# A change to a kernel

A Trainium2 kernel in raw Bass. Each change is traced through the code before it is run; then its result is given, and at the end why.

## The inputs

From the reference program:

~~~python
kernel_name = 'mk_lm_tower_d1_tok_ids768_r4_c4c8c2'
~~~

The reference program's inputs, by name, type and shape:

~~~text
x: int32 [4, 512]
L0_tok_weight: float32 [50257, 192]
L0_attn_qkv_weight: float32 [576, 192]
L0_attn_qkv_bias: float32 [576]
L0_attn_proj_weight: float32 [192, 192]
L0_attn_proj_bias: float32 [192]
L0_ffn_in_weight: float32 [768, 192]
L0_ffn_in_bias: float32 [768]
L0_ffn_out_weight: float32 [768, 192]
~~~

## The kernel

This version passes the check below. Parts that the changes do not touch are left out, as marked.

~~~python
from contextlib import ExitStack
import concourse.bass as bass
from concourse import mybir
F32 = mybir.dt.float32
F32R = mybir.dt.float32r
BF16 = mybir.dt.bfloat16
I32 = mybir.dt.int32
U32 = mybir.dt.uint32
ALU = mybir.AluOpType
ACT = mybir.ActivationFunctionType
AX = mybir.AxisListType
P = 128
HEADS = 12
# ... lines 14 to 17 left out
HPU = 4
TILE_COLS = 32
PARTS = 3
PRODUCTS = 7
# ... lines 22 to 26 left out
def decoder_layer(nc, x, emb, qkv_w, qkv_b, proj_w, proj_b, ffn_w1, ffn_b1, ffn_w2, out):
    BATCH, SEQ = x.shape
    C = emb.shape[1]
    F = ffn_w1.shape[0]
    HD = C // HEADS
    SCALE = float(HD) ** -0.5
    CH = C // 2
    CB = C - P
    WIDE = P + 2 * CB
    TT = SEQ // P
    NT = BATCH * TT
    GROUPS = HEADS // HPU
    STACK = PRODUCTS * HD
    ROWS = STACK + PARTS
    KT = TT
    FT = F // P
    UNIT_CH = HPU * HD
    UNITS = BATCH * GROUPS
    BLOCKS = (((0, 0), (0, 1)), ((1, 0), (1, 1)), ((0, 2), (1, 2)))
    QKT = len(BLOCKS)
    qk_parts = nc.dram_tensor("qk_parts", [BATCH, QKT, PARTS, P, SEQ], BF16, kind="Internal").ap()
    out_t = out.rearrange("b (p t) c -> b p t c", p=P)
    with ExitStack() as ctx:
        def sb(name, shape, dt=F32):
            return ctx.enter_context(nc.sbuf_tensor(name, shape, dt))
        def sem(name):
            return ctx.enter_context(nc.semaphore(name))
        ps = ctx.enter_context(nc.psum_tensor("ps", [P, 8, 512], F32))
        ids = sb("ids", [P, NT], I32)
        h = sb("h", [P, NT, C])
        z = sb("z", [P, 2, TT, WIDE])
        stats = sb("stats", [P, NT, 6])
        mv = sb("mv", [P, NT, 2])
        rstd = sb("rstd", [P, NT])
# ... lines 61 to 66 stand in the diff
        def borrow(kt, at, *shape):
            room = prob[:, kt:kt + 2, :, :].rearrange("p k h n -> p (k h n)")
            return room[:, at:at + shape[0] * shape[1]].rearrange("p (a b) -> p a b", a=shape[0])
        wq_nat = borrow(0, 0, QKT, WIDE)
        w1_nat = borrow(0, QKT * WIDE, FT, WIDE)
        wv_nat = borrow(0, (QKT + FT) * WIDE, 2, WIDE)[0:CH]
        wp_nat = borrow(0, (QKT + FT + 2) * WIDE, 2, WIDE)[0:CH]
        qk32, rest = borrow(2, 0, QKT, SEQ), borrow(2, QKT * SEQ, QKT, SEQ)
        qkvT = [sb(f"qkvT_{n}", [P, 2, 3 * C], F32R) for n in ("hi", "lo")]
        projT = [sb(f"projT_{n}", [P, 2, C], F32R) for n in ("hi", "lo")]
        w1T = [sb(f"w1T_{n}", [P, 2, F], F32R) for n in ("hi", "lo")]
        w2 = sb("w2", [P, FT, C])
        w2s = [sb(f"w2_{n}", [P, FT, C], F32R) for n in ("hi", "lo")]
        vbias = sb("vbias", [P, C])
        pbias = sb("pbias", [P, C])
        X = [[sb(f"X{i}_{n}", [P, SEQ], F32R) for n in ("hi", "lo", "both")] for i in range(2)]
        b1 = sb("b1", [P, FT])
        qkb = sb("qkb", [P, QKT])
        qkb_s = sb("qkb_s", [P, QKT])
        qk_scale = sb("qk_scale", [P, QKT])
        xT = sb("xT", [P, 2, BATCH * SEQ])
# ... lines 88 to 98 left out
        cs = sb("cs", [P, 2])
        inv = sb("inv", [P, 2])
        parts = sb("parts", [P, 2, QKT, PARTS, SEQ], BF16)
        room = parts[:, :, :, :, :].rearrange("p a b c n -> p (a b c n)").bitcast(F32)
        a_cur = room[:, 0:TT * WIDE].rearrange("p (t c) -> p t c", t=TT)
        hid32 = room[:, TT * WIDE:TT * WIDE + 2 * SEQ].rearrange("p (m n) -> p m n", m=2)
        v_all = sb("v_all", [P, BATCH, KT, C])
# ... lines 106 to 111 stand in the diff
        mrows = sb("mrows", [PARTS * HPU, SEQ], BF16)
        o_sb = z[:, 1, 0:2, :].rearrange("p t c -> p (t c)")
        rden = sb("rden", [P, TT, HPU])
        hid = [sb(f"hid_{n}", [P, FT, SEQ], F32R) for n in ("hi", "lo")]
        newton = sb("newton", [P, 3, NT])
        ids_in = sem("ids_in")
        gathered = [sem(f"gathered{b}") for b in range(BATCH)]
        wq_in, wp_in, w1_in, small_in, w2_in = (sem(n) for n in ("wq_in", "wp_in", "w1_in", "small_in", "w2_in"))
        consts = sem("consts")
        stats_done, aggr_done, rstd_steps, z_done = (sem(n) for n in ("stats_done", "aggr_done", "rstd_steps", "z_done"))
        root_done, wv_in = sem("root_done"), sem("wv_in")
# ... lines 123 to 128 stand in the diff
        qkb_ready = sem("qkb_ready")
        x_hi_done, x_lo_done, qk_mm, qk_taken, v_mm, v_taken = (sem(n) for n in ("x_hi_done", "x_lo_done", "qk_mm", "qk_taken", "v_mm", "v_taken"))
        hi_done, rest_done, mid_done, lo_done = (sem(n) for n in ("hi_done", "rest_done", "mid_done", "lo_done"))
        stored = [[sem(f"stored{i}_{j}") for j in range(QKT)] for i in range(2)]
        qk_in = [sem(f"qk_in{g}") for g in range(GROUPS)]
        m_in = [sem(f"m_in{g}") for g in range(GROUPS)]
        vu_ready = sem("vu_ready")
        a_mm, a_read = sem("a_mm"), sem("a_read")
        m_parts, m_turned, m_taken = (sem(n) for n in ("m_parts", "m_turned", "m_taken"))
        b_mm, p_ready = sem("b_mm"), sem("p_ready")
        pv_done = sem("pv_done")
        o_taken, o_turned, rden_ready, attn_ready = (sem(n) for n in ("o_taken", "o_turned", "rden_ready", "attn_ready"))
        a_copied, a_turned, aT_hi, aT_lo, proj_mm, h1_ready = (sem(n) for n in ("a_copied", "a_turned", "aT_hi", "aT_lo", "proj_mm", "h1_ready"))
        stats2, aggr2, eps2, rstd2, z2_done, z_turned, zT_hi, zT_lo = (sem(n) for n in ("stats2", "aggr2", "eps2", "rstd2", "z2_done", "z_turned", "zT_hi", "zT_lo"))
        f1_mm, gelu_done, hid_hi, hid_lo, f2_mm, y_ready, y_out = (sem(n) for n in ("f1_mm", "gelu_done", "hid_hi", "hid_lo", "f2_mm", "y_ready", "y_out"))
        def nat(tile, rows, j, c):
            return tile[0:rows, j, c * P:(c + 1) * P]
        weight_jobs = [(wq_in, 96, [(nat(wq_nat, P, j, c), j * P) for j in range(QKT)], qkvT, c, 0) for c in range(2)]
        weight_jobs += [(wv_in, 16, [(nat(wv_nat, CH, j, c), c * C + j * CH) for c in range(2) for j in range(2)],
                         qkvT, None, 2 * C)]
        weight_jobs += [(wp_in, 16, [(nat(wp_nat, CH, j, c), c * C + j * CH) for c in range(2) for j in range(2)],
                         projT, None, 0)]
        weight_jobs += [(w1_in, 16, [(nat(w1_nat, P, 3 * k + j, c), j * P) for j in range(3)], w1T, c, 3 * k * P)
                        for c in range(2) for k in range(2)]
        JOB_COLS = 3 * P
        def job_views(n):
            _, _, _, dst, c, col = weight_jobs[n]
            bank = ps[:, 4 + n % 4, 0:JOB_COLS]
            if c is None:
# ... lines 158 to 163 stand in the diff
        M_DMAS = 16 * PARTS
        EARLY = ((0,) * (QKT + TT), (0,) * (QKT + TT), (0, 0, 0, 0, 0, 1, 1), (3, 3, 3, 2, 2, 2, 2))
        def wait_apart(engine, semaphore, value):
            engine.wait_ge(semaphore, value)
            engine.sem_inc(passed, 1)
        passed = sem("passed")
        block = ctx.enter_context(nc.Block())
        @block.sync
        def _(sp):
            sp.dma_start(ids[:, :].rearrange("p (b t) -> p b t", t=TT), x.rearrange("b (p t) -> p b t", t=TT)).then_inc(ids_in, 16)
            for tile, halves in enumerate(BLOCKS):
                for half, (side, g) in enumerate(halves):
                    row = side * C + g * UNIT_CH
                    sp.dma_start(wq_nat[half * UNIT_CH:(half + 1) * UNIT_CH, tile, 0:C],
                                 qkv_w[row:row + UNIT_CH, :].rearrange("(h d) c -> d h c", d=HD)).then_inc(wq_in, 16)
            sp.dma_start(wv_nat[:, :, 0:C], qkv_w[2 * C:3 * C, :].rearrange("(j p) c -> p j c", p=CH)).then_inc(wv_in, 16)
            sp.dma_start(wp_nat[:, :, 0:C], proj_w.rearrange("(j p) c -> p j c", p=CH)).then_inc(wp_in, 16)
            sp.dma_start(w1_nat[:, :, 0:C], ffn_w1.rearrange("(j p) c -> p j c", p=P)).then_inc(w1_in, 16)
            for tile, halves in enumerate(BLOCKS):
                for half, (side, g) in enumerate(halves):
                    row = side * C + g * UNIT_CH
                    sp.dma_start(qkb[half * UNIT_CH:(half + 1) * UNIT_CH, tile:tile + 1],
                                 qkv_b[row:row + UNIT_CH].rearrange("(h d o) -> d h o", d=HD, o=1),
                                 allow_slow_non_contiguous=True).then_inc(small_in, 16)
            sp.dma_start(vbias[:, :], qkv_b[2 * C:3 * C].rearrange("(a c) -> a c", a=1).broadcast_to([P, C])).then_inc(small_in, 16)
# ... lines 189 to 194 stand in the diff
                    sp.dma_start(qk_parts[b, tile].rearrange("n r s -> r n s"), parts[:, b % 2, tile, :, :]).then_inc(stored[b % 2][tile], 16)
            def load_unit(b, g):
                for to, side, (n, count, first, step) in [(QS[g], 0, run) for run in Q_RUNS] + [(KS[g], 1, run) for run in K_RUNS]:
                    tile, half = next((i, j) for i in range(QKT) for j in range(2) if BLOCKS[i][j] == (side, g))
                    rows = slice(half * UNIT_CH, (half + 1) * UNIT_CH)
                    last = first + (count if step else 1)
                    piece = qk_parts[bass.ds(b, 1), tile, first:last, rows, :].rearrange(
# ... lines 202 to 208 stand in the diff
            store_parts(0, (2,))
            store_parts(1)
            load_unit(0, 1)
            store_parts(2)
            sp.wait_ge(stored[0][2], 16)
            load_unit(0, 2)
            store_parts(3)
            for tile in range(QKT):
                for buffer in stored:
                    sp.wait_ge(buffer[tile], 16 * BATCH // 2)
            with sp.Fori(1, BATCH) as b:
                for g in range(GROUPS):
                    sp.wait_ge(b_mm, PAIRS * KT * (GROUPS * (b - 1) + g + 1))
                    load_unit(b, g)
            with sp.Fori(0, BATCH) as b:
                sp.wait_ge(y_ready, 2 + 2 * b + 2)
                sp.dma_start(out_t[bass.ds(b, 1), :, :, :].rearrange("o p t c -> p (o t) c"),
                             h[:, bass.ds(TT * b, TT), :]).then_inc(y_out, 16)
            sp.wait_ge(y_out, 16 * BATCH)
        @block.gpsimd
        def _(gp):
            gp.wait_ge(ids_in, 16)
            def gather(b):
                for t in range(b * TT, (b + 1) * TT):
                    gp.indirect_dma_start(
# ... lines 234 to 237 left out
            gp.memset(ident[:, :], 0.0).then_inc(consts, 1)
            gp.memset(ident16[:, :], 0.0).then_inc(consts, 1)
            gp.wait_ge(consts, 2)
            for m in (ident, ident16):
                gp.affine_select(out=m[:, :], in_=m[:, :], compare_op=ALU.not_equal, fill=1.0,
                                 base=0, pattern=[[-1, P]], channel_multiplier=1).then_inc(consts, 1)
# ... lines 244 to 249 stand in the diff
            gp.wait_ge(xmax_ready, 1)
            gp.tensor_tensor(xpow[:, :], xmax[:, :], powers[:, 0, :], ALU.pow).then_inc(xpow_ready, 1)
            for n in range(QKT * BATCH):
                b, tile = n // QKT, n % QKT
                gp.wait_ge(mid_done, n + 1)
                gp.tensor_tensor(parts[:, b % 2, tile, 2, :], rest[:, tile, :], parts[:, b % 2, tile, 1, :], ALU.subtract).then_inc(lo_done, 1)
            def copy_v(b, g):
                chs = slice(g * UNIT_CH, (g + 1) * UNIT_CH)
                gp.tensor_tensor(
                    VU[g][:, :, :, 0:HD],
                    v_all[:, bass.ds(b, 1), :, chs].rearrange("p o t (h c) -> p (o t) h c", c=HD),
# ... lines 261 to 267 stand in the diff
            gp.tensor_tensor(h[:, :, :], h[:, :, :], pbias[:, :].unsqueeze(1).broadcast_to([P, NT, C]),
                             ALU.add).then_inc(bias_added, 1)
            gp.wait_ge(w2_in, 16)
            gp.tensor_copy(w2s[0][:, :, :], w2[:, :, :]).then_inc(w2_hi_done, 1)
            gp.wait_ge(w2_hi_done, 1)
            gp.tensor_tensor(w2s[1][:, :, :], w2[:, :, :], w2s[0][:, :, :].bitcast(F32), ALU.subtract).then_inc(w2_lo_done, 1)
            with gp.Fori(1, BATCH) as b:
                for g in range(GROUPS):
                    gp.wait_ge(pv_done, KT + KT * (GROUPS * (b - 1) + g + 1))
                    copy_v(b, g)
            def rstd_of(b):
                wait_apart(gp, aggr2, TT * b + TT)
                gp.tensor_scalar(rstd[:, 0:TT], mv[:, 0:TT, 1], EPS, None, ALU.add).then_inc(eps2, 1)
                gp.wait_ge(eps2, b + 1)
                gp.tensor_tensor(rstd[:, 0:TT], rstd[:, 0:TT], minus_half[:, 0:TT], ALU.pow).then_inc(rstd2, 1)
            def copy_attn(b):
                gp.wait_ge(attn_ready, 1 + GROUPS * (b + 1))
                if not (isinstance(b, int) and b == 0):
                    gp.wait_ge(a_turned, 2 * b)
                rows = attn[:, bass.ds(GROUPS * b, GROUPS), :, :].rearrange("p g t c -> p t g c")
                gp.tensor_copy(a_cur[:, :, 0:P].rearrange("p t (g c) -> p t g c", g=2),
# ... lines 289 to 323 stand in the diff
                for c, to in ((0, X[b % 2][0]), (1, X[b % 2][2])):
                    act.activation(to[:, :], xT[:, c, b * SEQ:(b + 1) * SEQ], ACT.Copy,
                                   scale=inv[:, c:c + 1]).then_inc(x_hi_done, 1)
            def max_rows(b, g, first=False):
                act.wait_ge(m_turned, GROUPS * b + g + 1)
                if not first:
                    before = (b, g - 1) if g else (b - 1, GROUPS - 1)
                    act.wait_ge(m_in[before[1]], M_DMAS * (before[0] + 1))
                act.activation(mrows[:, :], ps[0:PARTS * HPU, 7, :].bitcast(BF16)[:, 0:SEQ],
                               ACT.Copy).then_inc(m_taken, 1)
                act.wait_ge(m_taken, GROUPS * b + g + 1)
                for n in range(PARTS):
                    act.dma_start(QS[g][STACK + n:STACK + n + 1, :, :], mrows[n * HPU:(n + 1) * HPU, :]).then_inc(m_in[g], 16)
            def qkv_out(b, first=False):
                for tile in range(QKT):
                    act.wait_ge(qk_mm, QKT * b + tile + 1)
                    if not first:
                        act.wait_ge(lo_done, QKT * (b - 1) + tile + 1)
                    if b >= 2:
                        act.wait_ge(stored[b % 2][tile], 16 * (b // 2))
                    act.activation(qk32[:, tile, :], ps[:, 2 + tile, :], ACT.Identity, bias=qkb_s[:, tile:tile + 1],
                                   scale=qk_scale[:, tile:tile + 1]).then_inc(qk_taken, 1)
                    act.activation(parts[:, b % 2, tile, 0, :], ps[:, 2 + tile, :], ACT.Identity, bias=qkb_s[:, tile:tile + 1],
                                   scale=qk_scale[:, tile:tile + 1]).then_inc(hi_done, 1)
                for t in range(TT):
                    act.wait_ge(v_mm, TT * b + t + 1)
# ... lines 350 to 355 stand in the diff
                qkv_out(b, first=b == 0)
            max_rows(0, 0, first=True)
            def exps(step, kt):
                for pair in range(PAIRS):
                    act.wait_ge(b_mm, PAIRS * step + pair + 1)
                    if pair == 0:
                        act.wait_ge(pv_done, step + 1)
                    act.activation(prob[:, kt, 2 * pair:2 * pair + 2, :],
                                   ps[:, 2 + 2 * pair:4 + 2 * pair, :], ACT.Exp).then_inc(p_ready, 1)
            def out_copy(unit):
                act.wait_ge(pv_done, KT + KT * (unit + 1))
                act.wait_ge(o_turned, 1 + unit)
                act.activation(o_sb[:, :], ps[:, 6, :], ACT.Copy).then_inc(o_taken, 1)
            exps(0, 0)
            def unit_exps(b, g, last=False):
                unit = GROUPS * b + g
                exps(KT * unit + 1, 1)
                exps(KT * unit + 2, 2)
                if not last:
                    nb, ng = (b, g + 1) if g + 1 < GROUPS else (b + 1, 0)
                    max_rows(nb, ng)
                exps(KT * unit + 3, 3)
# ... lines 378 to 383 left out
            for g in range(GROUPS):
                unit_exps(BATCH - 1, g, last=g == GROUPS - 1)
            def high(b, buffer, bank, ready, done):
                for c, to in ((0, buffer[0]), (1, buffer[2])):
                    act.wait_ge(ready, 2 * b + c + 1)
                    act.activation(to[:, :], ps[:, bank + c, :], ACT.Copy).then_inc(done, 1)
            def gelus(b):
                for m in range(FT):
                    act.wait_ge(f1_mm, FT * b + m + 1)
                    act.wait_ge(hid_lo, FT * b + m + 1)
                    act.activation(hid32[:, m % 2, :], ps[:, 4 + m % 2, :], ACT.Gelu, bias=b1[:, m:m + 1]).then_inc(gelu_done, 1)
# ... lines 395 to 398 left out
            gelus(BATCH - 2)
            high(BATCH - 1, X[1], 0, z_turned, zT_hi)
            gelus(BATCH - 1)
        @block.vector
        def _(dve):
            dve.memset(eps[:, :], EPS).then_inc(filled, 1)
# ... lines 405 to 430 stand in the diff
                if n < 2:
                    dve.tensor_reduce(wmax_p[:, 0, n:n + 1], bank, AX.X, ALU.max,
                                      apply_absolute_value=True).then_inc(wmax_steps, 1)
                if n == 2:
                    dve.tensor_reduce(wmax_p[:, 1, :], bank, AX.X, ALU.max,
                                      apply_absolute_value=True).then_inc(wmax_steps, 1)
                dve.tensor_tensor(lo, bank, hi.bitcast(F32), ALU.subtract).then_inc(w_lo_done, 1)
            def largest(b):
# ... lines 439 to 446 stand in the diff
                for t in here:
                    dve.bn_stats(stats[:, t, :], h[:, t, :]).then_inc(stats_done, 1)
                dve.wait_ge(stats_done, (b + 1) * TT)
                for t in here:
                    dve.bn_aggr(mv[:, t, :], stats[:, t, :]).then_inc(aggr_done, 1)
                y, v = rstd[:, b * TT:(b + 1) * TT], newton[:, 0, b * TT:(b + 1) * TT]
                e = newton[:, 1, b * TT:(b + 1) * TT]
                dve.wait_ge(aggr_done, TT * (b + 1))
                dve.tensor_scalar(v, mv[:, b * TT:(b + 1) * TT, 1], EPS, None, ALU.add).then_inc(rstd_steps, 1)
                dve.wait_ge(root_done, b + 1)
                dve.reciprocal(y, root[:, b * TT:(b + 1) * TT]).then_inc(rstd_steps, 1)
                dve.wait_ge(rstd_steps, 5 * b + 2)
                dve.tensor_tensor(e, v, y, ALU.mult).then_inc(rstd_steps, 1)
                dve.wait_ge(rstd_steps, 5 * b + 3)
                dve.scalar_tensor_tensor(e, e, -0.5, y, ALU.mult, ALU.mult).then_inc(rstd_steps, 1)
                dve.wait_ge(rstd_steps, 5 * b + 4)
# ... lines 463 to 473 stand in the diff
                else:
                    largest(b - 1)
            largest(BATCH - 1)
            dve.wait_ge(xmax_steps, BATCH)
            dve.tensor_reduce(xmax[:, :], xmax_b[:, :, :], AX.X, ALU.max).then_inc(xmax_ready, 1)
            dve.wait_ge(wpow_ready, 1)
            dve.wait_ge(xpow_ready, 1)
            dve.tensor_tensor(raw[:, :], xpow[:, :], wpow[:, :], ALU.mult).then_inc(cs_steps, 1)
            dve.wait_ge(cs_steps, 1)
            dve.tensor_scalar(raw43[:, :], raw[:, :], FOUR_THIRDS_DOWN, None, ALU.mult).then_inc(cs_steps, 1)
            dve.wait_ge(cs_steps, 2)
            dve.tensor_scalar(cs[:, :].bitcast(U32), raw43[:, :].bitcast(U32), EXPONENT_BITS, None,
                              ALU.bitwise_and).then_inc(cs_steps, 1)
            dve.wait_ge(cs_steps, 3)
            dve.reciprocal(inv[:, :], cs[:, :]).then_inc(cs_steps, 2)
            dve.wait_ge(cs_steps, 5)
            def row_maximum(n, head, t):
                dve.wait_ge(a_mm, n + 1)
                dve.tensor_reduce(negmax[:, t, head:head + 1], ps[:, t % 2, :], AX.X, ALU.max,
                                  negate=True).then_inc(a_read, 1)
            def split_maximum(unit):
                dve.wait_ge(a_read, HPU * TT * (unit + 1))
# ... lines 496 to 499 left out
                dve.tensor_tensor(negrest[:, :, :], negmax[:, :, :], mparts[:, :, 0, :], ALU.subtract).then_inc(m_parts, 1)
# ... lines 501 to 503 left out
                dve.tensor_tensor(mparts[:, :, 2, :], negrest[:, :, :], mparts[:, :, 1, :], ALU.subtract).then_inc(m_parts, 1)
            def smooth_lo(b):
                hi, lo, both = X[b % 2]
                tokens = slice(b * SEQ, (b + 1) * SEQ)
                dve.wait_ge(x_hi_done, 2 * b + 1)
                dve.scalar_tensor_tensor(lo[:, :], xT[:, 0, tokens], inv[:, 0:1], hi[:, :].bitcast(F32),
                                         ALU.mult, ALU.subtract).then_inc(x_lo_done, 1)
# ... lines 511 to 522 stand in the diff
                dve.wait_ge(hi_done, n)
                dve.tensor_tensor(rest[:, tile, :], qk32[:, tile, :], parts[:, b % 2, tile, 0, :], ALU.subtract).then_inc(rest_done, 1)
                dve.wait_ge(rest_done, n)
                dve.tensor_copy(parts[:, b % 2, tile, 1, :], rest[:, tile, :]).then_inc(mid_done, 1)
            def chunk_maximum(chunk):
                for t in range(TT):
                    row_maximum(TT * chunk + t, chunk % HPU, t)
            def early_maxima(n, count):
                for i in range(n, n + count):
                    row_maximum(i, i // TT % HPU, i % TT)
                    if i == HPU * TT - 1:
                        split_maximum(0)
                return n + count
            early = 0
            for b in range(BATCH):
                if b + 1 < BATCH:
                    smooth_lo(b + 1)
                for tile in range(QKT):
                    split(b, tile)
                    early = early_maxima(early, EARLY[b][tile])
                early = early_maxima(early, sum(EARLY[b][QKT:]))
            early_maxima(early, LEAD * TT - early)
            def normalise(unit):
                o = ps[:, 7, :].rearrange("p (t h c) -> p t h c", t=TT, h=HPU)
                dve.wait_ge(o_turned, 1 + unit + 1)
                dve.reciprocal(rden[:, :, :], o[:, :, :, HD:HD + 1].rearrange("p t h o -> p t (h o)")).then_inc(rden_ready, 1)
                dve.wait_ge(rden_ready, unit + 1)
                dve.tensor_tensor(
                    attn[:, bass.ds(unit, 1), :, :].rearrange("p o t (h d) -> p (o t) h d", d=HD), o[:, :, :, 0:HD],
                    rden[:, :, :].unsqueeze(3).broadcast_to([P, TT, HPU, HD]), ALU.mult).then_inc(attn_ready, 1)
# ... lines 553 to 559 left out
            def high(b, buffer, bank, ready, done):
                for c, to in ((0, buffer[0]), (1, buffer[2])):
                    dve.wait_ge(ready, 2 * b + c + 1)
                    dve.tensor_copy(to[:, :], ps[:, bank + c, :]).then_inc(done, 1)
            def low(b, buffer, bank, hi_done, done):
                hi, lo, both = buffer
                dve.wait_ge(hi_done, 2 * b + 1)
                dve.tensor_tensor(lo[:, :], ps[:, bank, :], hi[:, :].bitcast(F32), ALU.subtract).then_inc(done, 1)
                dve.wait_ge(hi_done, 2 * b + 2)
                dve.tensor_tensor(both[CB:P, :], ps[CB:P, bank + 1, :], both[CB:P, :].bitcast(F32),
                                  ALU.subtract).then_inc(done, 1)
            def residual(b, bank):
                for i in range(2):
                    rows = h[:, bass.ds(TT * b + 2 * i, 2), :]
# ... lines 574 to 580 left out
                for t in range(TT):
                    dve.bn_aggr(mv[:, t, :], stats[:, t, :]).then_inc(aggr2, 1)
# ... lines 583 to 586 left out
            def split_hidden(b, tiles):
                for m in tiles:
# ... lines 589 to 591 left out
                    dve.tensor_tensor(hid[1][:, m, :], hid32[:, m % 2, :], hid[0][:, m, :].bitcast(F32),
                                      ALU.subtract).then_inc(hid_lo, 1)
            def result(b, i):
                rows = h[:, bass.ds(TT * b + 2 * i, 2), :]
# ... lines 596 to 628 left out
        @block.tensor
        def _(pe):
            mm = pe.matmul
            pe.nop().then_inc(pv_done, KT)
            pe.nop().then_inc(o_turned, 1)
            pe.nop().then_inc(attn_ready, 1)
# ... lines 635 to 658 stand in the diff
                for t in tiles:
                    if not (first and t < 2):
                        pe.wait_ge(a_read, TT * chunk + t - 1)
                    mm(ps[:, t % 2, :], QS[g][0:STACK, head, t * P:(t + 1) * P], KS[g][0:STACK, head, :],
                       start=True, stop=True).then_inc(a_mm, 1)
            def turn_max(unit):
                pe.wait_ge(m_parts, 4 * unit + 4)
                pe.wait_ge(attn_ready, 1 if isinstance(unit, int) and unit == 0 else unit)
                for t in range(TT):
                    last = pe.transpose(ps[0:PARTS * HPU, 7, :].bitcast(BF16)[:, t * P:(t + 1) * P],
                                        mparts[:, t, :, :].rearrange("p a h -> p (a h)"), ident16[:, :])
                last.then_inc(m_turned, 1)
            def scores(b, g, kt, step, pairs=range(PAIRS), first=False):
                if kt == 0 and 0 in pairs:
                    pe.wait_ge(m_in[g], M_DMAS * (b + 1))
                for pair in pairs:
                    if not first:
                        pe.wait_ge(p_ready, PAIRS * (step - 1) + pair + 1)
                    for head in (2 * pair, 2 * pair + 1):
                        last = mm(ps[:, 2 + head, :], KS[g][:, head, kt * P:(kt + 1) * P], QS[g][:, head, :],
                                  start=True, stop=True)
                    last.then_inc(b_mm, 1)
            def weigh(unit, g, kt, first=False):
                pe.wait_ge(p_ready, PAIRS * (KT * unit + kt + 1))
# ... lines 683 to 685 left out
                for head in range(HPU):
                    last = mm(ps[head * TILE_COLS:(head + 1) * TILE_COLS, 6, :], VU[g][:, kt, head, :],
                              prob[:, kt, head, :], start=kt == 0, stop=kt == KT - 1)
                last.then_inc(pv_done, 1)
            def turn_out(unit, final=False):
# ... lines 691 to 693 left out
                for t in range(TT):
                    last = pe.transpose(ps[:, 7, t * P:(t + 1) * P], o_sb[:, t * P:(t + 1) * P], ident[:, :])
                last.then_inc(o_turned, 1)
            def at(b, g, steps):
                return b + (g + steps) // GROUPS, (g + steps) % GROUPS
            def chunk(b, g, ahead, tiles=range(TT), first=False):
# ... lines 700 to 702 left out
                scores_for_max(nb, ng, ahead % HPU, HPU * (GROUPS * b + g) + ahead, tiles, first)
            def step(b, g, kt):
                unit = GROUPS * b + g
                nb, ng = at(b, g, (kt + 1) // KT)
                more = not (isinstance(nb, int) and nb == BATCH)
                for pair in range(PAIRS):
                    if more:
                        scores(nb, ng, (kt + 1) % KT, KT * unit + kt + 1, (pair,))
# ... lines 711 to 716 left out
            def turn(rows, bank, done):
                for c in range(2):
                    for t in range(TT):
                        last = pe.transpose(ps[:, bank + c, t * P:(t + 1) * P], rows[:, t, c * P:(c + 1) * P], ident[:, :])
                    last.then_inc(done, 1)
            def turn_attn(b, bank):
                pe.wait_ge(a_copied, 2 * b + 2)
                if bank:
# ... lines 725 to 731 stand in the diff
                for t in range(TT):
                    for i, (w, c, n) in enumerate(WX):
                        last = mm(ps[:, bank + t // 2, (t % 2) * 256:(t % 2) * 256 + C],
                                  X[0][n][:, t * P:(t + 1) * P], projT[w][:, c, :], start=i == 0, stop=i == 4)
                    if t % 2:
                        last.then_inc(proj_mm, 1)
            def ffn1(b):
                pe.wait_ge(zT_lo, 2 * b + 2)
                for m in range(FT):
                    if m >= 2:
                        pe.wait_ge(gelu_done, FT * b + m - 1)
                    for i, (w, c, n) in enumerate(WX):
                        last = mm(ps[:, 4 + m % 2, :], w1T[w][:, c, m * P:(m + 1) * P], X[1][n][:, :],
                                  start=i == 0, stop=i == 4)
                    last.then_inc(f1_mm, 1)
            def ffn2(b, half):
# ... lines 748 to 750 left out
                for t in (2 * half, 2 * half + 1):
                    for w, n in ((0, 0), (0, 1), (1, 0)):
                        for m in range(FT):
                            last = mm(ps[:, 6 + half, (t % 2) * 256:(t % 2) * 256 + C],
                                      hid[n][:, m, t * P:(t + 1) * P], w2s[w][:, m, :],
                                      start=m + n + w == 0, stop=m == FT - 1 and w == 1)
                last.then_inc(f2_mm, 1)
            def between(step):
                if step == LAST - 6:
                    pe.wait_ge(a_read, TT * HPU * UNITS)
# ... lines 761 to 770 left out
            def unit_steps(b, g):
                unit = GROUPS * b + g
                final = isinstance(b, int) and unit == UNITS - 1
                for kt in range(1, KT):
                    step(b, g, kt)
                    if isinstance(b, int):
                        between(KT * unit + kt)
                if not final:
                    nb, ng = at(b, g, 1)
                    step(nb, ng, 0)
                    if isinstance(b, int):
                        between(KT * unit + KT)
# ... lines 783 to 789 stand in the diff
                return n + count
            early, due = 0, 0
            for b in range(BATCH):
                for tile in range(QKT):
                    if b:
# ... lines 795 to 804 stand in the diff
                    early, due = early_banks(early, due), EARLY[b][tile]
                for t in range(TT):
                    n = TT * b + t
                    if n >= 3:
                        before = n - 3 if t >= 3 else TT * (b - 1) + (t if t else 3)
                        pe.wait_ge(v_taken, before + 1)
                    tok = slice(t * P, (t + 1) * P)
                    for i, (w, c, x_part) in enumerate(WX):
                        last = mm(ps[:, 5 + t % 3, 0:C], X[b % 2][x_part][:, tok], qkvT[w][:, c, 2 * C:3 * C],
                                  start=i == 0, stop=i == 4)
                    last.then_inc(v_mm, 1)
                    early, due = early_banks(early, due), EARLY[b][QKT + t]
            pe.wait_ge(v_taken, TT * (BATCH - 1) + 3)
            turn_max(0)
# ... lines 819 to 825 stand in the diff
                for g in range(GROUPS):
                    unit_steps(b, g)
            for g in range(GROUPS):
                unit_steps(BATCH - 1, g)
            pe.wait_ge(w2_lo_done, 1)
            with pe.Fori(0, BATCH - 2) as b:
# ... lines 832 to 846 left out
def kernel(**inputs):
# ... lines 848 to 857 left out
    shape = (*inputs['x'].shape, inputs['L0_tok_weight'].shape[1])
# ... lines 859 to 862 left out
~~~

## The check

Each version is built for the chip and then run in the instruction-level simulator with its race detector on. The run must end, and the outputs must be finite and agree with the reference within bounds. A version can fail by a data race, a semaphore race, a deadlock, NaN or inf, wrong values, a read of memory that it has not written, or a refusal by the build. The simulator fills memory that was never written with NaN and refuses most reads of bytes that still belong to an earlier tile.

## Change 1, to the kernel above

~~~diff
--- before.py
+++ after.py
@@ -61,6 +61,7 @@
         minus_half = sb("minus_half", [P, TT])
         eps = sb("eps", [P, 1])
         root = sb("root", [P, NT])
+        table = sb("table", [P, 1])
         ident = sb("ident", [P, P])
         ident16 = sb("ident16", [P, P], BF16)
         prob = sb("prob", [P, KT, HPU, SEQ])
@@ -106,6 +107,7 @@
         QS = [sb(f"QS{g}", [ROWS, HPU, SEQ], BF16) for g in range(GROUPS)]
         KS = [sb(f"KS{g}", [ROWS, HPU, SEQ], BF16) for g in range(GROUPS)]
         VU = [sb(f"VU{g}", [P, KT, HPU, TILE_COLS]) for g in range(GROUPS)]
+        ones = sb("ones", [PARTS, SEQ], BF16)
         negmax = sb("negmax", [P, TT, HPU])
         negrest = sb("negrest", [P, TT, HPU])
         mparts = sb("mparts", [P, TT, PARTS, HPU], BF16)
@@ -123,6 +125,8 @@
         w_hi_done, w_lo_done, bias_added = sem("w_hi_done"), sem("w_lo_done"), sem("bias_added")
         wmax_steps, w2_hi_done, w2_lo_done, doubled = (sem(n) for n in ("wmax_steps", "w2_hi_done", "w2_lo_done", "doubled"))
         turned, untied = sem("turned"), sem("untied")
+        w_turned, w_raw_done, w_lo_pool, z_twice, z2_twice = (sem(n) for n in ("w_turned", "w_raw_done", "w_lo_pool", "z_twice", "z2_twice"))
+        ones_in, far_scaled = sem("ones_in"), sem("far_scaled")
         xmax_steps, xmax_ready, wmax_ready = (sem(n) for n in ("xmax_steps", "xmax_ready", "wmax_ready"))
         xpow_ready, wpow_ready, cs_steps, w_scaled = (sem(n) for n in ("xpow_ready", "wpow_ready", "cs_steps", "w_scaled"))
         filled = sem("filled")
@@ -158,6 +162,14 @@
                 return (bank.rearrange("p (c n) -> p c n", c=2), *(d[:, :, col:col + C] for d in dst))
             return (bank, *(d[:, c, col:col + JOB_COLS] for d in dst))
         WJ = len(weight_jobs)
+        WEIGHTS_AFTER = ((), (4, 5), (6, 7), ())
+        QKV_JOBS = 3
+        def raw_weights(n):
+            room = v_all[:, :, :, :].rearrange("p b t c -> p (b t c)")
+            end = BATCH * KT * C - (WJ - 1 - n) * JOB_COLS
+            tile = room[:, end - JOB_COLS:end]
+            return tile.rearrange("p (c n) -> p c n", c=2) if weight_jobs[n][4] is None else tile
+        FILLED = 5 + 2 * QKT + 2 * GROUPS
         LAST = KT * UNITS - 1
         PAIRS = HPU // 2
         Q_DMAS = 16 * (len(Q_RUNS) + len(K_RUNS))
@@ -189,6 +201,9 @@
             sp.dma_start(pbias[:, :], proj_b.rearrange("(a c) -> a c", a=1).broadcast_to([P, C])).then_inc(small_in, 16)
             sp.dma_start(b1[:, :], ffn_b1.rearrange("(j p) -> p j", p=P), allow_slow_non_contiguous=True).then_inc(small_in, 16)
             sp.dma_start(w2[:, :, :], ffn_w2.rearrange("(j p) c -> p j c", p=P)).then_inc(w2_in, 16)
+            sp.wait_ge(filled, 5)
+            for g in range(GROUPS):
+                sp.dma_start(KS[g][STACK:ROWS, :, :], ones[:, :].unsqueeze(1).broadcast_to([PARTS, HPU, SEQ])).then_inc(ones_in, 16)
             def store_parts(b, tiles=range(QKT)):
                 for tile in tiles:
                     sp.wait_ge(lo_done, QKT * b + tile + 1)
@@ -202,7 +217,6 @@
                         "o n (d h) s -> (o n) d (h s)", d=HD).broadcast_to([count, HD, HPU * SEQ])
                     sp.dma_start(to[n * HD:(n + count) * HD, :, :].rearrange("r h s -> r (h s)"), piece).then_inc(qk_in[g], 16)
             store_parts(0, (0, 1))
-            sp.wait_ge(filled, 11)
             sp.wait_ge(stored[0][0], 16)
             sp.wait_ge(stored[0][1], 16)
             load_unit(0, 0)
@@ -244,6 +258,11 @@
             gather(1)
             gather(2)
             gather(3)
+            for n in range(QKV_JOBS, WJ):
+                _, hi, lo = job_views(n)
+                gp.wait_ge(w_raw_done, n + 1 - QKV_JOBS)
+                gp.wait_ge(w_hi_done, n + 1)
+                gp.tensor_tensor(lo, raw_weights(n), hi.bitcast(F32), ALU.subtract).then_inc(w_lo_pool, 1)
             gp.wait_ge(wmax_ready, 1)
             gp.wait_ge(filled, 4)
             gp.tensor_tensor(wpow[:, :], wmax[:, :], powers[:, 1, :], ALU.pow).then_inc(wpow_ready, 1)
@@ -261,7 +280,7 @@
                     vbias[:, chs].rearrange("p (h c) -> p h c", c=HD).unsqueeze(1).broadcast_to([P, KT, HPU, HD]),
                     ALU.add).then_inc(vu_ready, 1)
             gp.wait_ge(v_taken, TT * BATCH)
-            gp.wait_ge(filled, 17)
+            gp.wait_ge(filled, FILLED)
             for g in range(GROUPS):
                 copy_v(0, g)
             gp.wait_ge(z_done, 2 * NT)
@@ -289,35 +308,52 @@
                                rows[:, :, 0:2, :]).then_inc(a_copied, 1)
                 gp.tensor_copy(a_cur[:, :, P:WIDE].rearrange("p t (g c) -> p t g c", g=2),
                                rows[:, :, 2:3, :].broadcast_to([P, TT, 2, CB])).then_inc(a_copied, 1)
+            def twice(b):
+                wait_apart(gp, z2_done, TT * (b + 1))
+                gp.tensor_copy(z[:, 0, :, C:WIDE], z[:, 0, :, P:C]).then_inc(z2_twice, 1)
             copy_attn(0)
             rstd_of(0)
+            twice(0)
             copy_attn(1)
-            gp.wait_ge(z2_done, 2 * TT)
             rstd_of(1)
+            twice(1)
             with gp.Fori(2, BATCH) as b:
                 copy_attn(b)
-                gp.wait_ge(z2_done, 2 * TT * b)
                 rstd_of(b)
+                twice(b)
         @block.scalar
         def _(act):
             def roots(b):
                 here = slice(b * TT, (b + 1) * TT)
                 act.wait_ge(aggr_done, TT * (b + 1))
                 act.activation(root[:, here], mv[:, here, 1], ACT.Sqrt, bias=eps[:, 0:1]).then_inc(root_done, 1)
+            def high_weights(jobs):
+                for n in jobs:
+                    bank, hi, _ = job_views(n)
+                    act.wait_ge(w_turned, n + 1)
+                    if n >= QKV_JOBS:
+                        act.activation(raw_weights(n), bank, ACT.Copy).then_inc(w_raw_done, 1)
+                    act.activation(hi, bank, ACT.Copy).then_inc(w_hi_done, 1)
+            def twice(b):
+                act.wait_ge(z_done, TT * (b + 1))
+                act.activation(z[:, b % 2, :, C:WIDE], z[:, b % 2, :, P:C], ACT.Copy).then_inc(z_twice, 1)
             act.wait_ge(filled, 1)
-            for n in range(WJ):
-                bank, hi, _ = job_views(n)
-                act.wait_ge(turned, n + 1)
-                act.activation(hi, bank, ACT.Copy).then_inc(w_hi_done, 1)
+            act.activation(table[:, :], eps[:, :], ACT.Sqrt)
+            for tile, loaded, count in ((wq_nat, wq_in, 96), (wv_nat, wv_in, 16), (wp_nat, wp_in, 16), (w1_nat, w1_in, 16)):
+                act.wait_ge(loaded, count)
+                act.activation(tile[:, :, C:WIDE], tile[:, :, P:C], ACT.Copy).then_inc(doubled, 1)
+            high_weights(range(4))
             roots(0)
             for b in range(BATCH):
+                twice(b)
                 if b + 1 < BATCH:
                     roots(b + 1)
                 for k in (2 * b, 2 * b + 1):
-                    act.wait_ge(turned, WJ + k + 1)
+                    act.wait_ge(turned, k + 1)
                     act.activation(xT[:, k % 2, b * SEQ:(b + 1) * SEQ], ps[:, k % 4, :], ACT.Copy).then_inc(untied, 1)
+                high_weights(WEIGHTS_AFTER[b])
             act.wait_ge(qkb_ready, 1)
-            act.wait_ge(filled, 17)
+            act.wait_ge(filled, 5 + 2 * QKT)
             def smooth_hi(b):
                 if b >= 2:
                     act.wait_ge(v_mm, TT * (b - 1))
@@ -350,6 +386,8 @@
                     act.activation(v_all[:, b, t, :], ps[:, 5 + t % 3, 0:C], ACT.Copy).then_inc(v_taken, 1)
             act.wait_ge(cs_steps, 5)
             smooth_hi(0)
+            for part in qkvT:
+                act.activation(part[:, 1, :], part[:, 1, :].bitcast(F32), ACT.Copy, scale=cs[:, 1:2]).then_inc(far_scaled, 1)
             for b in range(BATCH):
                 if b + 1 < BATCH:
                     smooth_hi(b + 1)
@@ -405,26 +443,18 @@
             dve.memset(minus_half[:, :], -0.5).then_inc(filled, 1)
             dve.memset(powers[:, 0, :], ALPHA).then_inc(filled, 1)
             dve.memset(powers[:, 1, :], ALPHA - 1.0).then_inc(filled, 1)
-            for g in range(GROUPS):
-                dve.memset(KS[g][3 * 32:ROWS, :, :], 1.0).then_inc(filled, 1)
-                dve.memset(VU[g][:, :, :, HD:TILE_COLS], 0.0).then_inc(filled, 1)
-            dve.wait_ge(filled, 10)
-            for g in range(GROUPS):
-                dve.memset(VU[g][:, :, :, HD:HD + 1], 1.0)
-            dve.memset(newton[:, 2, :], 0.0).then_inc(filled, 1)
+            dve.memset(ones[:, :], 1.0).then_inc(filled, 1)
             for tile, halves in enumerate(BLOCKS):
                 for half, (side, _) in enumerate(halves):
                     dve.memset(qk_scale[half * UNIT_CH:(half + 1) * UNIT_CH, tile:tile + 1],
                                1.0 if side else SCALE).then_inc(filled, 1)
-            for tile, loaded, count in ((wq_nat, wq_in, 96), (wv_nat, wv_in, 16), (wp_nat, wp_in, 16), (w1_nat, w1_in, 16)):
-                dve.wait_ge(loaded, count)
-                dve.tensor_copy(tile[:, :, C:WIDE], tile[:, :, P:C]).then_inc(doubled, 1)
+            for g in range(GROUPS):
+                dve.memset(VU[g][:, :, :, HD:TILE_COLS], 0.0).then_inc(filled, 1)
+            dve.wait_ge(filled, FILLED - GROUPS)
+            for g in range(GROUPS):
+                dve.memset(VU[g][:, :, :, HD:HD + 1], 1.0).then_inc(filled, 1)
             def normal(to, rows, t, done):
-                dve.tensor_scalar(to[:, 0:P], rows[:, 0:P], mv[:, t, 0:1], rstd[:, t:t + 1],
-                                  ALU.subtract, ALU.mult).then_inc(done, 1)
-                dve.tensor_scalar(to[:, P:WIDE].rearrange("p (a c) -> p a c", a=2),
-                                  rows[:, P:C].unsqueeze(1).broadcast_to([P, 2, CB]), mv[:, t, 0:1], rstd[:, t:t + 1],
-                                  ALU.subtract, ALU.mult).then_inc(done, 1)
+                dve.tensor_scalar(to[:, 0:C], rows, mv[:, t, 0:1], rstd[:, t:t + 1], ALU.subtract, ALU.mult).then_inc(done, 1)
             def low_weights(n):
                 bank, hi, lo = job_views(n)
                 dve.wait_ge(w_hi_done, n + 1)
@@ -439,8 +469,6 @@
                 dve.wait_ge(untied, 2 * (b + 1))
                 dve.tensor_reduce(xmax_b[:, :, b], xT[:, :, b * SEQ:(b + 1) * SEQ], AX.X, ALU.max,
                                   apply_absolute_value=True).then_inc(xmax_steps, 1)
-            for n in range(WJ):
-                low_weights(n)
             for b in range(BATCH):
                 here = range(b * TT, (b + 1) * TT)
                 dve.wait_ge(gathered[b], 16 * TT)
@@ -463,11 +491,13 @@
                 dve.scalar_tensor_tensor(y, e, 1.5, y, ALU.add, ALU.mult).then_inc(rstd_steps, 1)
                 dve.wait_ge(rstd_steps, 5 * b + 5)
                 if b >= 2:
-                    dve.wait_ge(turned, WJ + 2 * (b - 1))
+                    dve.wait_ge(turned, 2 * (b - 1))
                 for t in here:
                     normal(z[:, b % 2, t % TT, :], h[:, t, :], t, z_done)
                 if b == 0:
-                    dve.wait_ge(wmax_steps, 3)
+                    for n in range(QKV_JOBS):
+                        low_weights(n)
+                    dve.wait_ge(wmax_steps, QKV_JOBS)
                     dve.tensor_tensor(wmax[:, :], wmax_p[:, 0, :], wmax_p[:, 1, :], ALU.max).then_inc(wmax_ready, 1)
                     dve.wait_ge(small_in, 16 * 9)
                     dve.tensor_tensor(qkb_s[:, :], qkb[:, :], qk_scale[:, :], ALU.mult).then_inc(qkb_ready, 1)
@@ -511,12 +541,9 @@
                 dve.wait_ge(x_hi_done, 2 * b + 2)
                 dve.scalar_tensor_tensor(both[CB:P, :], xT[CB:P, 1, tokens], inv[CB:P, 1:2],
                                          both[CB:P, :].bitcast(F32), ALU.mult, ALU.subtract).then_inc(x_lo_done, 1)
-            for c in range(2):
-                for part in qkvT:
-                    dve.tensor_scalar(part[:, c, :], part[:, c, :].bitcast(F32), cs[:, c:c + 1], None,
-                                      ALU.mult).then_inc(w_scaled, 1)
-                if c == 0:
-                    smooth_lo(0)
+            for part in qkvT:
+                dve.tensor_scalar(part[:, 0, :], part[:, 0, :].bitcast(F32), cs[:, 0:1], None, ALU.mult).then_inc(w_scaled, 1)
+            smooth_lo(0)
             def split(b, tile):
                 n = QKT * b + tile + 1
                 dve.wait_ge(qk_taken, n)
@@ -635,24 +662,32 @@
             pe.nop().then_inc(y_ready, 2)
             pe.nop().then_inc(hid_lo, 2)
             pe.wait_ge(consts, 4)
-            for n, (_, _, tiles, _, _, _) in enumerate(weight_jobs):
-                pe.wait_ge(doubled, (1, 1, 2, 3, 4, 4, 4, 4)[n])
-                if n >= 4:
-                    pe.wait_ge(w_lo_done, n - 3)
-                for src, col in tiles:
-                    rows = src.shape[0]
-                    last = pe.transpose(ps[:, 4 + n % 4, col:col + rows], src, ident[0:rows, 0:rows])
-                last.then_inc(turned, 1)
+            def turn_weights(jobs):
+                for n in jobs:
+                    pe.wait_ge(doubled, (1, 1, 2, 3, 4, 4, 4, 4)[n])
+                    if 4 <= n < 4 + QKV_JOBS:
+                        pe.wait_ge(w_lo_done, n - 3)
+                    if n >= 4 + QKV_JOBS:
+                        pe.wait_ge(w_hi_done, n - 3)
+                    for src, col in weight_jobs[n][2]:
+                        rows = src.shape[0]
+                        last = pe.transpose(ps[:, 4 + n % 4, col:col + rows], src, ident[0:rows, 0:rows])
+                    last.then_inc(w_turned, 1)
+            turn_weights(range(4))
             for b in range(BATCH):
-                pe.wait_ge(z_done, 2 * TT * (b + 1))
                 for c in range(2):
                     k = 2 * b + c
+                    if c == 0:
+                        pe.wait_ge(z_done, TT * (b + 1))
+                    else:
+                        pe.wait_ge(z_twice, b + 1)
                     if k >= 4:
                         pe.wait_ge(untied, k - 3)
                     for t in range(TT):
                         last = pe.transpose(ps[:, k % 4, t * P:(t + 1) * P],
                                             z[:, b % 2, t, c * P:(c + 1) * P], ident[:, :])
                     last.then_inc(turned, 1)
+                turn_weights(WEIGHTS_AFTER[b])
             def scores_for_max(b, g, head, chunk, tiles, first=False):
                 if head == 0 and 0 in tiles:
                     pe.wait_ge(qk_in[g], Q_DMAS * (b + 1))
@@ -725,7 +760,7 @@
                     pe.wait_ge(h1_ready, 2 * b)
                 turn(a_cur, bank, a_turned)
             def turn_z(b):
-                pe.wait_ge(z2_done, 2 * TT * (b + 1))
+                pe.wait_ge(z2_twice, b + 1)
                 turn(z[:, 0, :, :], 0, z_turned)
             def project(b, bank):
                 pe.wait_ge(aT_lo, 2 * b + 2)
@@ -783,7 +818,8 @@
                 turn_out(unit, final)
             WX = ((0, 0, 0), (0, 0, 1), (1, 0, 0), (0, 1, 2), (1, 1, 2))
             pe.wait_ge(untied, 2 * BATCH)
-            pe.wait_ge(w_lo_done, WJ)
+            pe.wait_ge(w_lo_done, QKV_JOBS)
+            pe.wait_ge(w_lo_pool, WJ - QKV_JOBS)
             def early_banks(n, count):
                 for i in range(n, n + count):
                     chunk(0, 0, i // TT, (i % TT,), first=i < TT)
@@ -795,10 +831,16 @@
                         pe.wait_ge(hi_done, QKT * (b - 1) + tile + 1)
                     cols = slice(tile * P, (tile + 1) * P)
                     for i, (w, c, n) in enumerate(WX):
-                        if tile == 0 and i in (0, 1, 3):
-                            if b == 0:
-                                pe.wait_ge(w_scaled, (1, 2, None, 4)[i])
-                            pe.wait_ge(x_hi_done, 2 * b + 1) if i == 0 else pe.wait_ge(x_lo_done, 2 * b + (i + 1) // 2)
+                        if b + tile == 0 and i == 0:
+                            pe.wait_ge(w_scaled, 2)
+                        if b + tile == 0 and i >= 3:
+                            pe.wait_ge(far_scaled, w + 1)
+                        if tile == 0 and i == 0:
+                            pe.wait_ge(x_hi_done, 2 * b + 1)
+                        if tile == 0 and i == 1:
+                            pe.wait_ge(x_lo_done, 2 * b + 1)
+                        if tile == 0 and i == 3:
+                            pe.wait_ge(x_lo_done, 2 * b + 2)
                         last = mm(ps[:, 2 + tile, :], qkvT[w][:, c, cols], X[b % 2][n][:, :],
                                   start=i == 0, stop=i == 4)
                     last.then_inc(qk_mm, 1)
@@ -819,7 +861,7 @@
             early_banks(early, LEAD * TT - early)
             pe.wait_ge(hi_done, QKT * BATCH)
             pe.wait_ge(v_taken, TT * BATCH)
-            pe.wait_ge(filled, 11)
+            pe.wait_ge(ones_in, 16 * GROUPS)
             scores(0, 0, 0, 0, first=True)
             step(0, 0, 0)
             with pe.Fori(0, BATCH - 1) as b:
~~~

### Trace

1. Hunks in order.
- Buffers: `table` [P,1] and `ones` [3,SEQ] bf16 are added.
- Semaphores: `w_turned`, `w_raw_done`, `w_lo_pool`, `z_twice`, `z2_twice`, `ones_in`, `far_scaled` are added.
- Helpers: `WEIGHTS_AFTER`, `QKV_JOBS` = 3, `raw_weights` (a view of `v_all`), `FILLED`.
- SP: rows 112:115 of each `KS[g]` are filled by DMA from `ones`; the wait for `filled` 11 goes.
- Pool: low halves for jobs 3..7; `filled` wait becomes `FILLED`; `twice` for the second norm; the `z2_done` waits move.
- ACT: table warm-up, doubling of the natural weights, `high_weights`, `twice`, scaling of `qkvT[:,1,:]`.
- DVE: memsets reordered, `normal` becomes one instruction, low halves only for jobs 0..2, and it scales c=0 only.
- PE: `turn_weights` interleaved with z transposes; waits on `z_done`, `z_twice`, `z2_twice`, `w_lo_pool`, `far_scaled`, `ones_in`.

2. Sizes. `BLOCKS` puts two units of `UNIT_CH` in 128 rows, so HD = 16, C = 192, CB = 64, WIDE = 256. SEQ = 512 fits one bank, so TT = KT = 4. `gather(0)` to `gather(3)` give BATCH = 4, so NT = 16. GROUPS = 3, STACK = 112, ROWS = 115, WJ = 8.

3. Does `filled` reach its thresholds? eps 1, minus_half 2, powers 3 and 4, ones 5, six `qk_scale` memsets 11, three VU zero fills 14, then `dve.wait_ge(filled, FILLED - GROUPS)` = 14, then three column-of-one memsets 17. `FILLED` = 5 + 6 + 6 = 17. SP waits 5 for `ones`, ACT 11 for `qk_scale`, Pool 17 for VU. All agree.

4. Who writes the KS rows? `load_unit` writes whole products of 16 rows, ending at 112, and the new DMA writes 112:115, so these do not overlap. `scores_for_max` reads only `0:STACK`. The full read in `scores` follows `pe.wait_ge(ones_in, 16 * GROUPS)` = 48, three DMAs of 16. The Trainium skill's DMA page says the full increment means that data has landed; here all three have to be full. The source repeats, the destination does not, which that page allows. Closed.

5. Weight banks. Jobs 0..3 use banks 4..7. Job 4 waits `w_lo_done` 1, job 5 waits 2, job 6 waits 3: DVE has finished with those banks. Job 7 reuses bank 7 of job 3, whose PSUM readers are now both on ACT; `pe.wait_ge(w_hi_done, 4)` follows the second of these. Does ACT's raw copy precede its hi copy in completion? The PSUM page calls the ScalarE queue strict FIFO, and the hi copy is issued after the raw one. Pool reads `raw_weights` in SBUF, never PSUM, so it is legal. The pool operands wait on both `w_raw_done` n-2 and `w_hi_done` n+1.

6. Does `raw_weights` overlap live v data? Job 3 has end 3072 − 4·384 = 1536, so columns 1152:1536; job 7 gets 2688:3072. ACT writes `v_all` only after `v_mm`, and PE issues those matmuls after `pe.wait_ge(w_lo_pool, WJ - QKV_JOBS)` = 5, when Pool has read everything. Closed.

7. Interleave, checked for a cycle. DVE b=0 writes z, then waits `w_hi_done` 1..3, which ACT gives after `w_turned` from PE; PE needs only `consts` and `doubled`. ACT then takes `z_done` 4, copies, waits `turned` 1 and 2. For b=2 DVE waits `turned` 2, for b=3 `turned` 4; both come from earlier trips. Jobs 4,5 follow b=1, jobs 6,7 follow b=2, after ACT's untied copies. Pool's loop ends when job 7 arrives, then does `wpow`, which DVE awaits only after its b loop. No cycle.

8. z contents. `normal` writes 0:192, ACT copies 128:192 into 192:256 after `z_done` 4(b+1). PE's c=0 reads 0:128 after `z_done`; c=1 reads 128:256 after `z_twice` b+1. The overwrite at b=2 waits `turned` 2, which follows the c=1 transposes of b=0 and so ACT's copy as well. Ordered.

9. Scaling. DVE scales c=0 of both parts after its own `cs_steps` 5 wait; ACT scales c=1 after `act.wait_ge(cs_steps, 5)`. PE waits `w_scaled` 2, then `far_scaled` 1 for i=3 (w=0) and 2 for i=4 (w=1). Disjoint and awaited.

10. The total of `z_done` has changed, so all its waits need a recount. Previously `normal` had two `.then_inc(done, 1)`, giving 8 per b and 32 in all. Now the single `dve.tensor_scalar(to[:, 0:C], ...).then_inc(done, 1)` gives 4 per b: 4, 8, 12, 16. PE and ACT waits were changed to `TT * (b + 1)`, at most 16. Pool's wait stands as a context line after `copy_v(0, g)`: `gp.wait_ge(z_done, 2 * NT)` = 32.

11. Can anything else supply the other 16? The printed `normal(..., z_done)` call runs in the DVE loop for b = 0..3 only. The PE priming nops touch `pv_done`, `o_turned`, `attn_ready`, `y_ready`, `hid_lo`. The second norm has its own counter, `z2_done`, awaited by `wait_apart(gp, z2_done, TT * (b + 1))`; its call lines are left out. Even if such lines raised `z_done`, they would need `rstd2` from `rstd_of`, which Pool issues after this wait. Pool therefore stops at 16 < 32.

12. Consequence: Pool never reaches the `bias_added` add, `w2_lo_done`, the later `copy_v` calls or `copy_attn`. PE's `pe.wait_ge(w2_lo_done, 1)` alone can then never pass, and SP's `y_ready` wait beyond the primed 2 starves. The stop does not depend on timing.

13. Second norm, for completeness: `twice(b)` waits `z2_done` 4(b+1), copies, and PE waits `z2_twice` b+1; the counts are consistent but unreachable.

14. Weighing: the weight interleave, the borrowed `v_all` and the KS row fill all close, with no race found before the stop. The stale Pool wait for 32 on a semaphore that ends at 16 is certain on every schedule. The forecast is a hang.

Verdict before the run: it deadlocks (chance of passing: 2 in 100).

### Result

The version deadlocked.

~~~text
DeadlockException: Deadlock detected!
simulate(): machine quiescent with 9 timeline(s) still parked — deadlock:
  The program has branches, so an instruction said to be still to come may never run.
  Core 0: PL is stuck at I-355 (TensorTensor, kernel.py:287): z_done (Sem114) is 16 and must be >= 32. Everything found on this core that adds to it has run; DVE I-1201 (TensorScalarPtr, kernel.py:457) is the last in program order.
  Core 0: SP is stuck at I-3413 (FusedRegOps, just before kernel.py:218): b_mm (Sem170) is 28 and must be >= 32. PE I-2181 (Matmult, kernel.py:713) adds 1 on each pass of its loop, and PE is stuck in that loop at I-2694; 43 more instructions would add to it.
  Core 0: PE is stuck at I-2694 (EventSemaphore, just before kernel.py:722): vu_ready (Sem164) is 3 and must be >= 4. PL I-376 (TensorTensor, kernel.py:277) would add 1, but comes 7 instructions after I-355, where PL is stuck; 2 more instructions would add to it.
  Core 0: DVE is stuck at I-1449 (TensorReduce, kernel.py:522): a_mm (Sem165) is 79 and must be >= 80. PE I-2194 (Matmult, kernel.py:697) adds 1 on each pass of its loop, and PE is stuck in that loop at I-2694; 63 more instructions would add to it.
  Core 0: ACT is stuck at I-687 (RegisterAlu, just before kernel.py:401): b_mm (Sem170) is 28 and must be >= 29. PE I-2181 (Matm
~~~

## Trying a fix

Steps 10 to 12 found this fault: PL stuck at I-355 with z_done 16 against 32 is `gp.wait_ge(z_done, 2 * NT)`, left behind by the single increment in `normal`. A repair can lower the threshold to NT, which still covers every first-norm read of `h`.

~~~diff
--- before.py
+++ after.py
@@ -284,5 +284,5 @@
             for g in range(GROUPS):
                 copy_v(0, g)
-            gp.wait_ge(z_done, 2 * NT)
+            gp.wait_ge(z_done, NT)
             gp.tensor_tensor(h[:, :, :], h[:, :, :], pbias[:, :].unsqueeze(1).broadcast_to([P, NT, C]),
                              ALU.add).then_inc(bias_added, 1)
~~~

`normal` raises `z_done` once for each of the 16 tiles, so NT is reached exactly when DVE has read all of `h`, and the bias add keeps its ordering. The new risk lies in code that the stop hid: `twice`, the moved `z2_done` waits, and second-norm lines left out here. Its printed counts are TT per batch in both `twice` and `turn_z`, and agree, so a pass is likely. Chance of passing: 88 in 100.

The patched version passed the check.

The patched version passed the check; it was not run on a chip. The patch cures the fault: `gp.wait_ge(z_done, NT)` asks for the full new total, so the add of `pbias` still follows every first-norm read of `h`. It gives up no part of the change and adds no order. The pass also covers `twice` and the second norm, which the stop had hidden, though no hunk was tested alone. The text of the try is wrong on one count: `twice` waits for `z2_done` at TT per batch, but `turn_z` waits for `z2_twice`, which rises by one per batch. The calls that raise `z2_done` are left out, so for them the pass is the evidence, not the printed code.

## Why change 1 failed

The deciding rule is that a wait for more than all increments together never passes; it comes from the code's arithmetic and the message. Before the change, the two increments in `normal` made the total equal to Pool's threshold of `2 * NT`. A chip would hang too: the Trainium skill's page on debugging hangs names an unsatisfiable semaphore wait as a cause of kernel hangs.

The trace in hindsight. The forecast was right. Step 10 decided it, with the old total, the new total and the unchanged Pool wait; step 11 ruled out another source. Step 12 is incomplete: PE stopped earlier, at `vu_ready` 3 of 4, before `w2_lo_done` mattered, and SP stopped at `b_mm` 28 of 32, before its `y_ready` wait. Step 7 holds: the weight interleave ran through without a cycle. Step 10 is loose in saying that the ACT wait was changed: the `z_done` wait in ACT's `twice` is new, and only PE's was rewritten. Step 13 rested partly on left-out `z2_done` lines; the patched version ran through them and passed.

To carry over. When a change alters how often or by how much a semaphore is incremented, for instance by merging two instructions that each increment it, list every wait on that semaphore on every engine, context lines outside the diff's edits included, and compare each threshold with the new total.
